# A change to a kernel

A Trainium2 kernel in Tile for eight cores. Each change is traced through the code before it is run; then its result is given, and at the end why.

## The inputs

From the reference program:

~~~python
kernel_name = 'mk_conv_seq_d2_conv_nhwc96_6575f0'
~~~

The reference program's inputs, by name, type and shape, before any split over the cores:

~~~text
x: bfloat16 [4, 128, 96, 96]
L0_conv_g_w: bfloat16 [64, 128]
L0_conv_g_b: bfloat16 [64]
L0_conv_theta_w: bfloat16 [64, 128]
L0_conv_theta_b: bfloat16 [64]
L0_conv_phi_w: bfloat16 [64, 128]
L0_conv_phi_b: bfloat16 [64]
L0_conv_W_w: bfloat16 [128, 64]
L0_conv_W_b: bfloat16 [128]
L0_conv_bn_gamma: bfloat16 [128]
L0_conv_bn_beta: bfloat16 [128]
L0_conv_bn_mean: bfloat16 [128]
L0_conv_bn_var: bfloat16 [128]
L1_conv_g_w: bfloat16 [64, 128]
L1_conv_g_b: bfloat16 [64]
L1_conv_theta_w: bfloat16 [64, 128]
L1_conv_theta_b: bfloat16 [64]
L1_conv_phi_w: bfloat16 [64, 128]
L1_conv_phi_b: bfloat16 [64]
L1_conv_W_w: bfloat16 [128, 64]
L1_conv_W_b: bfloat16 [128]
L1_conv_bn_gamma: bfloat16 [128]
L1_conv_bn_beta: bfloat16 [128]
L1_conv_bn_mean: bfloat16 [128]
L1_conv_bn_var: bfloat16 [128]
~~~

## The kernel

This version passes the check below.

~~~python
import concourse.bass as bass
import concourse.tile as tile
from concourse import mybir
from concourse.libnrt import (
    PhysicalAddress,
    get_dma_mask_from_physical,
    logical_to_physical_core_id,
)
from concourse.masks import make_identity
BF16 = mybir.dt.bfloat16
F32 = mybir.dt.float32
ALU = mybir.AluOpType
AX = mybir.AxisListType
ACTF = mybir.ActivationFunctionType
ENG = mybir.EngineType
C, CI, H, W = 128, 64, 96, 96
HQ = 48 * 96
SHIFT = 32.0
GW = 66
PIECES = [[0, 1, 2], [3, 4], [5, 6, 7, 8]]
PIECE_OF = {t: k for k, ts in enumerate(PIECES) for t in ts}
PIECE_W = [len(t) * (128 + GW) for t in PIECES]
HALF = [0, 0, 1, 0, 1, 0, 1, 0, 1]
CHUNKS = [[(512 * c, 512) for c in range(9)], [(512 * c, 512) for c in range(8)] + [(4096, 384), (4480, 128)]]
def input_shard_spec():
    return {}
def half_of(side, t):
    return 1 if (side == 1 and t == 0) else HALF[t]
def make_groups():
    seq = [(0, 0, 0, 0), (0, 1, 0, 0), (0, 0, 0, 1), (0, 0, 0, 2), (0, 1, 0, 1), (0, 1, 0, 2)]
    def add(l, chs, side, tiles):
        for ch in chs:
            seq.extend((l, ch, side, t) for t in tiles)
    for pr in ((3, 4), (5, 6), (7, 8)):
        add(0, (0, 1), 0, pr)
    add(0, (0, 1), 1, (0, 1, 2))
    for pr in ((3, 4), (5, 6), (7, 8)):
        add(0, (0, 1), 1, pr)
    def full(l, ch):
        add(l, (ch,), 0, range(1, 9))
        seq.extend([(l, ch, 0, 0), (l, ch, 1, 0)])
        add(l, (ch,), 1, range(1, 9))
    for ch in range(2, 9):
        full(0, ch)
    for ch in (0, 1):
        add(1, (ch,), 0, (1, 2, 3, 4, 0))
        add(1, (ch,), 1, (0, 1, 2, 3, 4))
    add(1, (0, 1), 0, range(5, 9))
    add(1, (0, 1), 1, range(5, 9))
    for ch in range(2, 8):
        full(1, ch)
    groups = [[[seq[0]]]]
    rest = seq[1:]
    groups += [[[v] for v in rest[i:i + 2]] for i in range(0, len(rest), 2)]
    for ch in (8, 9):
        lo = [(1, ch, 0, t) for t in (0, 1, 3, 5, 7)] + [(1, ch, 1, t) for t in (1, 3, 5, 7)]
        hi = [(1, ch, 1, t) for t in (0, 2, 4, 6, 8)] + [(1, ch, 0, t) for t in (2, 4, 6, 8)]
        per = 512 // CHUNKS[1][ch][1]
        groups += [[lo[j:j + per], hi[j:j + per]] for j in range(0, 9, per)]
    return groups
def kernel(tc, ins, outs):
    nc = tc.nc
    out = outs[0]
    x_in = ins["x"]
    all8 = [list(range(8))]
    with (
        tc.sbuf_pool(name="const", bufs=1) as cp,
        tc.sbuf_pool(name="work", bufs=2) as wp,
        tc.sbuf_pool(name="pp", bufs=22) as pp,
        tc.psum_pool(name="ps_s", bufs=2) as ps_s,
        tc.psum_pool(name="ps_acc", bufs=1) as ps_acc,
        tc.psum_pool(name="ps_m", bufs=2) as ps_m,
    ):
        xs = cp.tile([C, HQ], BF16, name="xs")
        ov = cp.tile([C, 8, HQ], BF16, name="ov")
        th = cp.tile([128, HQ], BF16, name="th")
        own = [[cp.tile([128, PIECE_W[k]], BF16, name=f"own{l}_{k}") for k in range(3)] for l in range(2)]
        rcv = [[cp.tile([128, PIECE_W[k]], BF16, name=f"rcv{l}_{k}") for k in range(3)] for l in range(2)]
        rca = [cp.tile([128, 128], BF16, name=f"rca{l}") for l in range(2)]
        phc = [[[cp.tile([128, len(PIECES[k]) * 128], BF16, name=f"phc{l}_{s}_{k}") for k in range(3)] for s in range(2)] for l in range(2)]
        rcps = cp.tile([128, 2, 10, 4], F32, name="rcps")
        negc = cp.tile([128, 1], F32, name="negc")
        warm = cp.tile([128, 1], F32, name="warm")
        ident = cp.tile([128, 128], BF16, name="ident")
        aa = [cp.tile([128, 128], BF16, name=f"aa{l}") for l in range(2)]
        zz = cp.tile([128, 512], BF16, name="zz")
        mhalf = cp.tile([128, 2], F32, name="mhalf")
        veps = cp.tile([128, 2], F32, name="veps")
        rstd = cp.tile([128, 2], F32, name="rstd")
        mean = [cp.tile([128, 1], F32, name=f"mean{l}") for l in range(2)]
        prm = []
        for l in range(2):
            prm.append({
                "tp": cp.tile([128, 128], BF16, name=f"tp{l}"),
                "gw": cp.tile([64, 128], BF16, name=f"gw{l}"),
                "tb": cp.tile([128, 1], BF16, name=f"tb{l}"),
                "ww": cp.tile([128, 64], BF16, name=f"ww{l}"),
                "gb": cp.tile([64, 1], BF16, name=f"gb{l}"),
                "bn": cp.tile([128, 5], BF16, name=f"bn{l}"),
                "wt": cp.tile([128, 384], BF16, name=f"wt{l}"),
                "tbf": cp.tile([128, 1], F32, name=f"tbf{l}"),
                "inv": cp.tile([128, 1], F32, name=f"inv{l}"),
                "wsc": cp.tile([128, 64], BF16, name=f"wsc{l}"),
                "wT": cp.tile([64, 128], BF16, name=f"wT{l}"),
                "dlt": cp.tile([128, 1], F32, name=f"dlt{l}"),
                "beff": cp.tile([128, 1], F32, name=f"beff{l}"),
            })
        def wload(eng, l):
            g = lambda n: ins[f"L{l}_conv_{n}"][:]
            eng.dma_start(out=prm[l]["tp"][0:64, :], in_=g("theta_w"))
            eng.dma_start(out=prm[l]["tp"][64:128, :], in_=g("phi_w"))
            eng.dma_start(out=prm[l]["gw"][:], in_=g("g_w"))
        def bload(eng, l):
            g = lambda n: ins[f"L{l}_conv_{n}"][:]
            for h in range(2):
                eng.dma_start(out=prm[l]["tb"][h * 64:(h + 1) * 64, :], in_=g("theta_b")[:, None])
        def eload(eng, l):
            g = lambda n: ins[f"L{l}_conv_{n}"][:]
            eng.dma_start(out=prm[l]["ww"][:], in_=g("W_w"))
            eng.dma_start(out=prm[l]["gb"][:], in_=g("g_b")[:, None])
            for j, nm in enumerate(["W_b", "bn_gamma", "bn_beta", "bn_mean", "bn_var"]):
                eng.dma_start(out=prm[l]["bn"][:, j:j + 1], in_=g(nm)[:, None])
        nc.vector.memset(zz[:], 0.0)
        g0 = lambda nm: ins[f"L0_conv_{nm}"][:]
        nc.gpsimd.dma_start(out=prm[0]["gw"][:], in_=g0("g_w"))
        make_identity(nc, ident[:])
        nc.scalar.dma_start(out=prm[0]["tp"][64:128, :], in_=g0("phi_w"))
        with tc.manual_schedule(engines={ENG.SP}):
            nc.sync.dma_start(out=prm[0]["tp"][0:64, :], in_=g0("theta_w"))
            for k in range(3):
                for arm in tc.SwitchCoreId([ENG.SP], n=128):
                    r = arm.logical % 8
                    src = x_in[r // 2, :, (r % 2) * 48 + 16 * k:(r % 2) * 48 + 16 * k + 16, :].rearrange("c h w -> c (h w)")
                    nc.sync.dma_start(out=xs[:, k * 1536:(k + 1) * 1536], in_=src)
                if k == 0:
                    bload(nc.sync, 0)
            eload(nc.sync, 0)
            wload(nc.sync, 1)
            bload(nc.sync, 1)
            eload(nc.sync, 1)
        nc.vector.memset(negc[:], -SHIFT)
        nc.vector.memset(rcps[:], 1.0)
        for l in range(2):
            for k in range(3):
                nc.gpsimd.memset(own[l][k][:, len(PIECES[k]) * 128:], 1.0)
        nc.gpsimd.memset(mhalf[:], -0.5)
        def m_tile(shape, dt, name):
            return ps_m.tile(shape, dt, name=name, tag="m")
        def prep_weights(l):
            d = prm[l]
            pt = m_tile([128, 192], BF16, "pt")
            nc.tensor.transpose(pt[:, 0:128], d["tp"][:], ident[:])
            nc.tensor.transpose(pt[:, 128:192], d["gw"][:], ident[0:64, 0:64])
            nc.vector.tensor_copy(d["wt"][:, 0:128], pt[:, 64:192])
            dup = lambda v: v.unsqueeze(1).to_broadcast([128, 2, 64])
            nc.vector.tensor_copy(d["wt"][:, 128:256].rearrange("p (a b) -> p a b", a=2), dup(pt[:, 64:128]))
            nc.vector.tensor_copy(d["wt"][:, 256:384].rearrange("p (a b) -> p a b", a=2), dup(pt[:, 0:64]))
            nc.vector.tensor_copy(d["tbf"][:], d["tb"][:])
        def prep_rstd():
            for l in range(2):
                nc.vector.tensor_scalar(out=veps[:, l:l + 1], in0=prm[l]["bn"][:, 4:5], scalar1=1e-5, scalar2=None, op0=ALU.add)
            nc.gpsimd.tensor_tensor(out=rstd[:], in0=veps[:], in1=mhalf[:], op=ALU.pow)
        def prep_bn(l):
            d = prm[l]
            bn = d["bn"]
            nc.vector.tensor_mul(d["inv"][:], rstd[:, l:l + 1], bn[:, 1:2])
            nc.vector.tensor_scalar(out=d["wsc"][:], in0=d["ww"][:], scalar1=d["inv"][:, 0:1], scalar2=None, op0=ALU.mult)
            nc.vector.tensor_sub(d["dlt"][:], bn[:, 0:1], bn[:, 3:4])
            nc.vector.scalar_tensor_tensor(out=d["beff"][:], in0=d["dlt"][:], scalar=d["inv"][:, 0:1], in1=bn[:, 2:3], op0=ALU.mult, op1=ALU.add)
            pw = m_tile([64, 128], BF16, "pw")
            nc.tensor.transpose(pw[:], d["wsc"][:], ident[:])
            nc.vector.tensor_copy(d["wT"][:], pw[:])
        def prep_bn2(l):
            d = prm[l]
            pb = m_tile([128, 1], F32, "pb")
            nc.tensor.matmul(pb[:], lhsT=d["wT"][:], rhs=d["gb"][:], start=True, stop=True)
            nc.vector.tensor_add(d["beff"][:], d["beff"][:], pb[:])
        def theta_mm(l, ch, ps):
            nc.tensor.matmul(ps, lhsT=prm[l]["wt"][:, 256:384], rhs=xs[:, ch * 512:(ch + 1) * 512], start=True, stop=True)
        def theta(l, ch):
            pth = m_tile([128, 512], F32, "pth")
            theta_mm(l, ch, pth[:])
            nc.vector.tensor_scalar(out=th[:, ch * 512:(ch + 1) * 512], in0=pth[:], scalar1=prm[l]["tbf"][:, 0:1], scalar2=None, op0=ALU.add)
        def pcol(t):
            k = PIECE_OF[t]
            return k, PIECES[k].index(t)
        def pool2(dst, ps):
            nc.vector.tensor_reduce(
                out=dst.rearrange("p (r j) -> p r j", j=16),
                in_=ps.rearrange("p (r a j b) -> p r j a b", a=2, b=2, j=16),
                axis=AX.XY, op=ALU.max)
        def conv_mm(l, t, ps, w0):
            rb, cg = divmod(t, 3)
            xt = xs[:].rearrange("c (h w) -> c h w", w=W)[:, rb * 16:(rb + 1) * 16, cg * 32:(cg + 1) * 32]
            nc.tensor.matmul(ps, lhsT=prm[l]["wt"][:, w0:w0 + 128], rhs=xt, start=True, stop=True)
        def conv_pool(l, t, ps):
            k, j = pcol(t)
            pool2(own[l][k][:, j * 128:(j + 1) * 128], ps)
        def conv(l, t, ps):
            conv_mm(l, t, ps, HALF[t] * 64)
            conv_pool(l, t, ps)
        def conv_a(l, ps):
            conv_mm(l, 0, ps, 128)
            conv_a_pool(l, ps)
        def conv_a_pool(l, ps):
            pool2(aa[l][:], ps)
            nc.vector.tensor_reduce(out=mean[l][:], in_=aa[l][:], axis=AX.X, op=ALU.add)
            sub(l, phc[l][0][0][0:64, 0:128], aa[l][0:64, :], 0, 64)
        def sub(l, dst, src, p0=0, p1=128):
            nc.vector.tensor_scalar(out=dst, in0=src, scalar1=128.0, scalar2=mean[l][p0:p1, 0:1], op0=ALU.mult, op1=ALU.subtract)
        def center(l, t0, t1):
            k, j0 = pcol(t0)
            _, j1 = pcol(t1)
            sl = slice(j0 * 128, (j1 + 1) * 128)
            sub(l, phc[l][0][k][:, sl], own[l][k][:, sl])
        def g_transpose(l, k, act=False):
            nt = len(PIECES[k])
            pgt = m_tile([128, nt, 64], F32, "pgt")
            for j, t in enumerate(PIECES[k]):
                gs = slice(64 - HALF[t] * 64, 128 - HALF[t] * 64)
                nc.tensor.matmul(pgt[:, j, :], lhsT=own[l][k][:, j * 128:(j + 1) * 128], rhs=ident[:, gs], start=True, stop=True)
            off = nt * 128
            gv = own[l][k][:, off:off + nt * GW].rearrange("p (n e) -> p n e", e=GW)
            if act:
                nc.scalar.activation(gv[:, :, 0:64], pgt[:], ACTF.Copy)
            else:
                nc.vector.tensor_copy(gv[:, :, 0:64], pgt[:])
        def gsl(l, side, t):
            k, j = pcol(t)
            off = len(PIECES[k]) * 128 + j * GW
            return (own if side == 0 else rcv)[l][k][:, off:off + 65]
        def phl(l, side, t):
            k, j = pcol(t)
            h = half_of(side, t)
            return phc[l][side][k][h * 64:(h + 1) * 64, j * 128:(j + 1) * 128]
        shared = [r[:] for rr in rcv for r in rr] + [r[:] for r in rca] + [ov[:]]
        with tc.collective(replica_groups=all8, shared_outs=shared, sems=16) as cc:
            def pair_mask(ps):
                return get_dma_mask_from_physical(ps, ps ^ 1)
            pair_bits = bin(get_dma_mask_from_physical(0, 1)).count("1")
            def exchange(l, k):
                sem = cc.sems[l * 3 + k]
                for arm in tc.SwitchCoreId([ENG.Pool], n=128):
                    ps = arm.pa.phys
                    pa = PhysicalAddress.from_phys(ps ^ 1)
                    kw = dict(remote_sem=sem, pid=pa.pnc, routing_id=pa.rid, dma_engine_mask=pair_mask(ps))
                    cc.remote_dma(rcv[l][k][:], own[l][k][:], **kw)
                    if k == 0:
                        cc.remote_dma(rca[l][64:128, :], own[l][0][0:64, 0:128], **kw)
            def receive(l, k):
                sem = cc.sems[l * 3 + k]
                acq = [rcv[l][k][:]] + ([rca[l][64:128, :]] if k == 0 else [])
                cc.wait_inc(sem, pair_bits * len(acq), acquire=acq)
                nt = len(PIECES[k])
                if k == 0:
                    sub(l, phc[l][1][0][64:128, 0:128], rca[l][64:128, :], 64, 128)
                c0 = 128 if k == 0 else 0
                sub(l, phc[l][1][k][:, c0:nt * 128], rcv[l][k][:, c0:nt * 128])
            def send_out(ch):
                sem = cc.sems[6 + ch]
                q0, qn = CHUNKS[1][ch]
                sl = slice(q0, q0 + qn)
                dst = out.rearrange("b c (t h) w -> c b t (h w)", t=2)
                src = ov[:].rearrange("p (b t) q -> p b t q", t=2)
                last = ch == 9
                for arm in tc.SwitchCoreId([ENG.Pool, ENG.SP] + [ENG.Activation] * last, n=256):
                    lg = arm.logical
                    base = lg - lg % 8
                    r = lg % 8
                    nid = arm.node_id_4 & 1
                    phys = [logical_to_physical_core_id(base + q, nid, trn_type="TRN2") for q in range(8)]
                    if r == 0:
                        tot = sum(bin(get_dma_mask_from_physical(phys[q], phys[0])).count("1") for q in range(1, 8))
                        cc.wait_inc(sem, tot, acquire=[ov[:, 1:8, sl]])
                        for t in range(2):
                            eng = nc.scalar if last and t else nc.sync
                            eng.dma_start(out=dst[:, :, t, sl], in_=src[:, :, t, sl])
                    else:
                        pa = PhysicalAddress.from_phys(phys[0])
                        cc.remote_dma(ov[:, r, sl], ov[:, 0, sl], remote_sem=sem, pid=pa.pnc, routing_id=pa.rid,
                                      dma_engine_mask=get_dma_mask_from_physical(phys[r], phys[0]))
            groups = make_groups()
            n = len(groups)
            s_ps, p_sb = {}, {}
            received = set()
            total = {}
            for g in groups:
                for b in g:
                    for v in b:
                        total[v[:2]] = total.get(v[:2], 0) + 1
            def ensure(i):
                if i >= n:
                    return
                for b in groups[i]:
                    for (l, ch, side, t) in b:
                        key = (l, PIECE_OF[t])
                        if side == 1 and key not in received:
                            received.add(key)
                            receive(*key)
            def width(g):
                return len(g[0]) * CHUNKS[g[0][0][0]][g[0][0][1]][1]
            def qk(i):
                g = groups[i]
                nb = 2
                s = ps_s.tile([128, nb, 512], F32, name=f"s{nb}", tag=f"s{nb}")
                s_ps[i] = s
                cols = max(len(b) for b in g)
                for c in range(cols):
                    for j, b in enumerate(g):
                        if c >= len(b):
                            continue
                        l, ch, side, t = b[c]
                        q0, qn = CHUNKS[l][ch]
                        h = half_of(side, t)
                        nc.tensor.matmul(s[:, j, c * qn:(c + 1) * qn], lhsT=phl(l, side, t),
                                         rhs=th[h * 64:(h + 1) * 64, q0:q0 + qn], start=True, stop=True)
            pvq = []
            def ex(i):
                g = groups[i]
                nb = 2
                w = width(g)
                p = pp.tile([128, nb, 512], BF16, name=f"p{nb}", tag=f"p{nb}")
                nc.scalar.activation(p[:, 0:len(g), 0:w], s_ps.pop(i)[:, 0:len(g), 0:w], ACTF.Exp, bias=-SHIFT, scale=1.0 / 128)
                for j, b in enumerate(g):
                    for c, v in enumerate(b):
                        pvq.append((v, p, j, c))
            accs, done, ys = {}, {}, {}
            tasks = []
            def pv(entry):
                (l, ch, side, t), p, j, c = entry
                q0, qn = CHUNKS[l][ch]
                key = (l, ch)
                if key not in accs:
                    accs[key] = [ps_acc.tile([128, 4, 65], F32, name=f"acc{h}", tag=f"acc{h}") for h in range(2)]
                    done[key] = 0
                acc = accs[key]
                k = done[key]
                done[key] += 1
                g1 = gsl(l, side, t)
                for qt in range(qn // 128):
                    for h in range(2):
                        nc.tensor.matmul(acc[h][:, qt, :], lhsT=p[h * 64:(h + 1) * 64, j, c * qn + qt * 128:c * qn + (qt + 1) * 128],
                                         rhs=g1[h * 64:(h + 1) * 64, :],
                                         start=(k == 0 and qt == 0), stop=(done[key] == total[key]),
                                         skip_group_check=True)
                return done[key] == total[key]
            def norm(l, ch):
                a0, a1 = accs[(l, ch)]
                nq = CHUNKS[l][ch][1] // 128
                t0 = wp.tile([128, 4, 65], F32, name="t0", tag="t0")
                nc.vector.tensor_copy(t0[:, 0:nq, :], a0[:, 0:nq, :])
                nc.vector.tensor_add(t0[:, 0:nq, :], t0[:, 0:nq, :], a1[:, 0:nq, :])
                r = rcps[:, l, ch, 0:nq]
                nc.vector.reciprocal(r, t0[:, 0:nq, 64])
                y = wp.tile([128, 4, 64], BF16, name="y", tag="y")
                nc.vector.tensor_mul(y[:, 0:nq, :], t0[:, 0:nq, 0:64], r.unsqueeze(2).to_broadcast([128, nq, 64]))
                ys[(l, ch)] = y
            def transp(l, ch):
                y = ys[(l, ch)]
                nq = CHUNKS[l][ch][1] // 128
                pt = m_tile([64, 4, 128], BF16, "pty")
                for qt in range(nq):
                    nc.tensor.transpose(pt[:, qt, :], y[:, qt, :], ident[:])
                yt = wp.tile([64, 512], BF16, name="yt", tag="yt")
                nc.vector.tensor_copy(yt[:, 0:nq * 128], pt[:, 0:nq, :].rearrange("p a b -> p (a b)"))
                ys[(l, ch)] = yt
            def wconv(l, ch):
                yt = ys.pop((l, ch))
                q0, qn = CHUNKS[l][ch]
                po = m_tile([128, 512], F32, "po")
                nc.tensor.matmul(po[:, 0:qn], lhsT=prm[l]["wT"][:], rhs=yt[:, 0:qn], start=True, stop=True)
                sl = slice(q0, q0 + qn)
                dst = xs[:, sl] if l == 0 else ov[:, 0, sl]
                nc.vector.scalar_tensor_tensor(out=dst, in0=po[:, 0:qn], scalar=prm[l]["beff"][:, 0:1], in1=xs[:, sl], op0=ALU.add, op1=ALU.add)
                if l == 1:
                    send_out(ch)
            def conv_task(t):
                conv(1, t, m_tile([128, 512], F32, "pph")[:])
                if t in (2, 4, 6, 8):
                    center(1, t - 1, t)
            def conv_a_task():
                conv_a(1, m_tile([128, 512], F32, "pph")[:])
            def g_task(k):
                g_transpose(1, k)
                exchange(1, k)
            def finish_chunk(l, ch, i):
                norm(l, ch)
                new = [(0, i + 2, lambda: transp(l, ch)), (0, i + 4, lambda: wconv(l, ch))]
                if l == 0:
                    if ch == 8:
                        for t in PIECES[2]:
                            new.append((0, i + 5, lambda t=t: conv_task(t)))
                        new.append((0, i + 8, lambda: g_task(2)))
                        new.append((1, i + 8, lambda: theta(1, ch)))
                    else:
                        new.append((1, i + 6, lambda: theta(1, ch)))
                        if ch == 2:
                            new.append((1, i + 6, conv_a_task))
                            new.append((1, i + 6, lambda: conv_task(0)))
                            new.append((1, i + 6, lambda: conv_task(1)))
                            new.append((1, i + 6, lambda: conv_task(2)))
                            new.append((1, i + 6, lambda: g_task(0)))
                        if ch == 5:
                            new.append((1, i + 6, lambda: conv_task(3)))
                            new.append((1, i + 6, lambda: conv_task(4)))
                            new.append((1, i + 6, lambda: g_task(1)))
                tasks.extend(new)
            def run_tasks(i, cap):
                for k in range(cap):
                    ready = [j for j, t in enumerate(tasks) if t[1] <= i]
                    if not ready:
                        return k
                    tasks.pop(min(ready, key=lambda j: (tasks[j][0], j)))[2]()
                return cap
            with tc.manual_schedule(engines={ENG.PE, ENG.Activation, ENG.DVE}):
                nc.scalar.activation(warm[:], negc[:], ACTF.Exp, bias=-SHIFT, scale=1.0)
                wz = [ps_s.tile([128, 2, 512], F32, name="s2", tag="s2") for _ in range(2)]
                for j in range(9):
                    nc.tensor.matmul(wz[j % 2][:, 0, :], lhsT=zz[:, 0:128], rhs=zz[:], start=True, stop=True)
                prep_weights(0)
                banks = {}
                nka = [0]
                def mm(t, tag):
                    if tag == "m":
                        ps = m_tile([128, 512], F32, "pka")
                    else:
                        ps = ps_acc.tile([128, 512], F32, name=f"k{tag}", tag=tag)
                    banks[t] = ps
                    if t == "a":
                        conv_mm(0, 0, ps[:], 128)
                    else:
                        conv_mm(0, t, ps[:], HALF[t] * 64)
                def pool(t):
                    if t == "a":
                        conv_a_pool(0, banks[t][:])
                    else:
                        conv_pool(0, t, banks[t][:])
                def theta_pe(ch):
                    ps = m_tile([128, 512], F32, "pth")
                    theta_mm(0, ch, ps[:])
                    banks["t", ch] = ps
                def theta_act(ch):
                    nc.scalar.activation(th[:, ch * 512:(ch + 1) * 512], banks["t", ch][:], ACTF.Identity, bias=prm[0]["tbf"][:], scale=1.0)
                def filler():
                    ps = m_tile([128, 512], F32, "fill")
                    nc.tensor.matmul(ps[:], lhsT=zz[:, 0:128], rhs=zz[:], start=True, stop=True)
                mm("a", "m")
                theta_pe(0)
                mm(1, "acc0")
                mm(2, "acc1")
                pool("a")
                mm(3, "m")
                theta_act(0)
                pool(1)
                center(0, 1, 1)
                qk(0)
                mm(0, "acc0")
                ex(0)
                theta_pe(1)
                theta_act(1)
                pool(2)
                center(0, 2, 2)
                qk(1)
                mm(4, "acc1")
                qk(2)
                pool(0)
                pool(3)
                mm(5, "m")
                ex(1)
                g_transpose(0, 0, act=True)
                exchange(0, 0)
                mm(6, "acc0")
                pool(4)
                center(0, 3, 4)
                qk(3)
                ex(2)
                mm(7, "acc1")
                pool(5)
                qk(4)
                ex(3)
                g_transpose(0, 1, act=True)
                exchange(0, 1)
                mm(8, "acc0")
                pool(6)
                center(0, 5, 6)
                qk(5)
                ex(4)
                pool(7)
                qk(6)
                pool(8)
                center(0, 7, 8)
                ex(5)
                qk(7)
                g_transpose(0, 2, act=True)
                exchange(0, 2)
                tasks.append((0, 6, prep_rstd))
                for ch in range(2, 9):
                    tasks.append((0.2 if ch == 2 else 1, 6, lambda ch=ch: theta(0, ch)))
                tasks.append((0, 10, lambda: prep_bn(0)))
                tasks.append((0, 12, lambda: prep_bn2(0)))
                tasks.append((0.5, 14, lambda: prep_weights(1)))
                tasks.append((0.5, 16, lambda: prep_bn(1)))
                tasks.append((0.5, 18, lambda: prep_bn2(1)))
                for i in range(6, n):
                    ex(i)
                    ensure(i + 3)
                    if i + 2 < n:
                        qk(i + 2)
                    budget = 3 * 512
                    fin = False
                    cur = None
                    k = 0
                    while budget > 0 and k < len(pvq) and not fin:
                        v = pvq[k][0]
                        if cur is None:
                            open_ = [c for c in accs if done[c] < total[c]]
                            cur = open_[0] if open_ else v[:2]
                        if v[:2] != cur:
                            k += 1
                            continue
                        budget -= CHUNKS[v[0]][v[1]][1]
                        fin = pv(pvq.pop(k))
                    if fin:
                        finish_chunk(cur[0], cur[1], i)
                    did = run_tasks(i, 1)
                    if budget >= 1024 and not did:
                        filler()
                i = n
                while pvq or tasks:
                    while pvq:
                        v = pvq[0][0]
                        if pv(pvq.pop(0)):
                            finish_chunk(v[0], v[1], i)
                            break
                    run_tasks(i + 100, 100)
~~~

## The check

Each version is built for the chip and then run in the instruction-level simulator with its race detector on. The run must end, and the outputs must be finite and agree with the reference within bounds. A version can fail by a data race, a semaphore race, a deadlock, NaN or inf, wrong values, a read of memory that it has not written, or a refusal by the build. The simulator fills memory that was never written with NaN and refuses most reads of bytes that still belong to an earlier tile. Tile gives a tile its slot at its first write; tiles of one tag take their slots in the order in which the code first writes them, while other ready work may be reordered; a deadlock over slots is found when the kernel is built. The race detector takes semaphore waits and drains, with what follows from them, as order. Queue order serves between TensorE's matmuls and transposes, except in the row-tile case below; on another engine it does not order a compute instruction's write after an earlier compute instruction's read, whatever the distance. It also counts as data races, when nothing orders them, two engines on one PSUM bank and 32-partition quadrant, reads included; two matmuls from different row tiles of one tiling mode into one bank and quadrant; and two Pool instructions in which different Q7 cores both read or both write the same 16 partitions, the cores being counted from each operand's start partition. A wait on an engine's compute instruction covers its earlier compute instructions. Most reads of SBUF or PSUM bytes last written under another tensor's name are refused, padding included.

## Change 1, to the kernel above

~~~diff
--- before.py
+++ after.py
@@ -22,6 +22,12 @@
 PIECE_W = [len(t) * (128 + GW) for t in PIECES]
 HALF = [0, 0, 1, 0, 1, 0, 1, 0, 1]
 CHUNKS = [[(512 * c, 512) for c in range(9)], [(512 * c, 512) for c in range(8)] + [(4096, 384), (4480, 128)]]
+SPLIT = [(0, 1), (0, 1, 2)]
+def part_of(v):
+    l, ch, side, t = v
+    if ch not in SPLIT[l]:
+        return (l, ch, 0)
+    return (l, ch, side if l == 0 else int(t >= 5))
 def input_shard_spec():
     return {}
 def half_of(side, t):
@@ -42,12 +48,12 @@
         add(l, (ch,), 1, range(1, 9))
     for ch in range(2, 9):
         full(0, ch)
-    for ch in (0, 1):
+    for ch in SPLIT[1]:
         add(1, (ch,), 0, (1, 2, 3, 4, 0))
         add(1, (ch,), 1, (0, 1, 2, 3, 4))
-    add(1, (0, 1), 0, range(5, 9))
-    add(1, (0, 1), 1, range(5, 9))
-    for ch in range(2, 8):
+    add(1, SPLIT[1], 0, range(5, 9))
+    add(1, SPLIT[1], 1, range(5, 9))
+    for ch in range(3, 8):
         full(1, ch)
     groups = [[[seq[0]]]]
     rest = seq[1:]
@@ -66,7 +72,7 @@
     with (
         tc.sbuf_pool(name="const", bufs=1) as cp,
         tc.sbuf_pool(name="work", bufs=2) as wp,
-        tc.sbuf_pool(name="pp", bufs=22) as pp,
+        tc.sbuf_pool(name="pp", bufs=16) as pp,
         tc.psum_pool(name="ps_s", bufs=2) as ps_s,
         tc.psum_pool(name="ps_acc", bufs=1) as ps_acc,
         tc.psum_pool(name="ps_m", bufs=2) as ps_m,
@@ -287,12 +293,16 @@
             for g in groups:
                 for b in g:
                     for v in b:
-                        total[v[:2]] = total.get(v[:2], 0) + 1
+                        total[part_of(v)] = total.get(part_of(v), 0) + 1
             def ensure(i):
                 if i >= n:
                     return
                 for b in groups[i]:
                     for (l, ch, side, t) in b:
+                        need = ("theta", l, CHUNKS[l][ch][0] // 512)
+                        late = [k for k, v in enumerate(tasks) if len(v) > 3 and v[3] == need]
+                        if late:
+                            tasks.pop(late[0])[2]()
                         key = (l, PIECE_OF[t])
                         if side == 1 and key not in received:
                             received.add(key)
@@ -329,7 +339,7 @@
             def pv(entry):
                 (l, ch, side, t), p, j, c = entry
                 q0, qn = CHUNKS[l][ch]
-                key = (l, ch)
+                key = part_of(entry[0])
                 if key not in accs:
                     accs[key] = [ps_acc.tile([128, 4, 65], F32, name=f"acc{h}", tag=f"acc{h}") for h in range(2)]
                     done[key] = 0
@@ -344,17 +354,29 @@
                                          start=(k == 0 and qt == 0), stop=(done[key] == total[key]),
                                          skip_group_check=True)
                 return done[key] == total[key]
-            def norm(l, ch):
-                a0, a1 = accs[(l, ch)]
+            parts = {}
+            def norm(key):
+                l, ch, seg = key
+                a0, a1 = accs[key]
                 nq = CHUNKS[l][ch][1] // 128
-                t0 = wp.tile([128, 4, 65], F32, name="t0", tag="t0")
-                nc.vector.tensor_copy(t0[:, 0:nq, :], a0[:, 0:nq, :])
+                if ch in SPLIT[l] and seg == 0:
+                    t0 = wp.tile([128, 4, 65], F32, name="part", tag="part", bufs=3)
+                    parts[l, ch] = t0
+                else:
+                    t0 = wp.tile([128, 4, 65], F32, name="t0", tag="t0")
+                if (l, ch) in parts and seg == 1:
+                    nc.vector.tensor_add(t0[:], parts[l, ch][:], a0[:])
+                else:
+                    nc.vector.tensor_copy(t0[:, 0:nq, :], a0[:, 0:nq, :])
                 nc.vector.tensor_add(t0[:, 0:nq, :], t0[:, 0:nq, :], a1[:, 0:nq, :])
+                if ch in SPLIT[l] and seg == 0:
+                    return False
                 r = rcps[:, l, ch, 0:nq]
                 nc.vector.reciprocal(r, t0[:, 0:nq, 64])
                 y = wp.tile([128, 4, 64], BF16, name="y", tag="y")
                 nc.vector.tensor_mul(y[:, 0:nq, :], t0[:, 0:nq, 0:64], r.unsqueeze(2).to_broadcast([128, nq, 64]))
                 ys[(l, ch)] = y
+                return True
             def transp(l, ch):
                 y = ys[(l, ch)]
                 nq = CHUNKS[l][ch][1] // 128
@@ -383,17 +405,21 @@
             def g_task(k):
                 g_transpose(1, k)
                 exchange(1, k)
-            def finish_chunk(l, ch, i):
-                norm(l, ch)
-                new = [(0, i + 2, lambda: transp(l, ch)), (0, i + 4, lambda: wconv(l, ch))]
+            def finish_chunk(key, i):
+                if not norm(key):
+                    return
+                l, ch, _ = key
+                lag = (1, 2) if (l, ch) == (1, 8) else (2, 4)
+                pr = -1 if (l, ch) == (0, 8) else 0
+                new = [(pr, i + lag[0], lambda: transp(l, ch)), (pr, i + lag[1], lambda: wconv(l, ch))]
                 if l == 0:
                     if ch == 8:
                         for t in PIECES[2]:
-                            new.append((0, i + 5, lambda t=t: conv_task(t)))
-                        new.append((0, i + 8, lambda: g_task(2)))
-                        new.append((1, i + 8, lambda: theta(1, ch)))
+                            new.append((-1, i + 5, lambda t=t: conv_task(t)))
+                        new.append((-1, i + 8, lambda: g_task(2)))
+                        new.append((1, i + 8, lambda: theta(1, ch), ("theta", 1, ch)))
                     else:
-                        new.append((1, i + 6, lambda: theta(1, ch)))
+                        new.append((1, i + 6, lambda: theta(1, ch), ("theta", 1, ch)))
                         if ch == 2:
                             new.append((1, i + 6, conv_a_task))
                             new.append((1, i + 6, lambda: conv_task(0)))
@@ -473,6 +499,7 @@
                 pool(4)
                 center(0, 3, 4)
                 qk(3)
+                filler()
                 ex(2)
                 mm(7, "acc1")
                 pool(5)
@@ -487,15 +514,18 @@
                 ex(4)
                 pool(7)
                 qk(6)
+                filler()
                 pool(8)
                 center(0, 7, 8)
+                g_transpose(0, 2)
+                exchange(0, 2)
+                filler()
                 ex(5)
                 qk(7)
-                g_transpose(0, 2, act=True)
-                exchange(0, 2)
+                filler()
                 tasks.append((0, 6, prep_rstd))
                 for ch in range(2, 9):
-                    tasks.append((0.2 if ch == 2 else 1, 6, lambda ch=ch: theta(0, ch)))
+                    tasks.append((0.2 if ch == 2 else 1, 6, lambda ch=ch: theta(0, ch), ("theta", 0, ch)))
                 tasks.append((0, 10, lambda: prep_bn(0)))
                 tasks.append((0, 12, lambda: prep_bn2(0)))
                 tasks.append((0.5, 14, lambda: prep_weights(1)))
@@ -506,7 +536,10 @@
                     ensure(i + 3)
                     if i + 2 < n:
                         qk(i + 2)
-                    budget = 3 * 512
+                    backlog = len(pvq) > 4
+                    budget = (3 if backlog and i % 2 == 0 else 2) * 512
+                    if i >= n - 4:
+                        budget = 8 * 512
                     fin = False
                     cur = None
                     k = 0
@@ -514,22 +547,22 @@
                         v = pvq[k][0]
                         if cur is None:
                             open_ = [c for c in accs if done[c] < total[c]]
-                            cur = open_[0] if open_ else v[:2]
-                        if v[:2] != cur:
+                            cur = open_[0] if open_ else part_of(v)
+                        if part_of(v) != cur:
                             k += 1
                             continue
                         budget -= CHUNKS[v[0]][v[1]][1]
                         fin = pv(pvq.pop(k))
                     if fin:
-                        finish_chunk(cur[0], cur[1], i)
-                    did = run_tasks(i, 1)
-                    if budget >= 1024 and not did:
+                        finish_chunk(cur, i)
+                    did = run_tasks(i, 0 if backlog and i % 2 == 0 and not any(t[0] < 0 for t in tasks) else 1)
+                    if budget >= 512 and not did:
                         filler()
                 i = n
                 while pvq or tasks:
                     while pvq:
                         v = pvq[0][0]
                         if pv(pvq.pop(0)):
-                            finish_chunk(v[0], v[1], i)
+                            finish_chunk(part_of(v), i)
                             break
                     run_tasks(i + 100, 100)
~~~

### Trace

1. The diff in order.
   - `SPLIT`, `part_of`: an accumulation is keyed (l, ch, seg). The seg is the side for layer 0 ch 0, 1, and `t >= 5` for layer 1 ch 0, 1, 2.
   - `make_groups`: layer 1 ch 2 joins the split set; the full chunks become `range(3, 8)`.
   - Pool `pp`: 22 to 16 slots.
   - `total`, `pv`, main loop and tail use part keys.
   - `ensure`: runs a still-queued theta task early.
   - `norm`: new tag `part` (bufs=3, [128,4,65] F32), added back at seg 1.
   - `finish_chunk`: returns early for seg 0; new priorities and lags.
   - Prologue: fillers in tag `m`; `g_transpose(0, 2)` moves earlier and its copy goes to DVE.
   - Main loop: budget of 3 or 2 entries (`8 * 512` from `i >= n - 4`), task cap 0 or 1, filler threshold 512.

2. Sequence numbers. Layer 0 split chunks take 0..35, ch 2..8 take 36..161, and layer 1 split chunks take 162..215: three runs of ten (162..191), then side 0 tiles 5..8 at 192..203, then side 1 tiles 5..8 at 204..215. Ch 3..7 take 216..305. Entry s lies in group ceil(s/2), so iteration i has entries up to 2i. Ch 8 and 9 add 9 + 3 groups, so n = 166.

3. Do 16 `pp` slots deadlock? `ex(i)` needs a free slot among the 16, while PE holds `qk(i+2)`, which waits on `ex(i)`, ahead of later `pv` calls. So it is enough that every entry of group g is popped by iteration g+15.
   - i=6: 0,2,3; i=7: 6,7; i=8: 10,11,14; i=9: 15 completes (0,0,0).
   - i=10..13: 1,4,5 / 8,9 / 12,13,16 / 17 completes (0,1,0). Entry 1 (group 1) goes at 10, limit 16.
   - i=14..17 complete (0,0,1); i=18..21 complete (0,1,1); ch 2 ends at 28 with entry 53.
   - After that `len(pvq)` hovers at 4 or 5. Ch 3 ends at 37, ch 4 at 46, ch 5 at 55, ch 6 at 64, ch 7 at 73, ch 8 at 82.
   - Layer 1: (1,0,0) ends at 87, (1,1,0) at 92, (1,2,0) at 97. Part (1,0,1) takes 192..195 at 98 and 99, stalls until 204 arrives at 102, and ends at 104. Entry 196 (group 98) goes at 105, entry 200 (group 100) at 109, entry 215 at 112. Entry 216 (group 108) goes at 113.
   The largest lag is about nine groups, below 16, so no cycle arises here.

4. Does an accumulator pair get reopened while open? `open_` picks any key with `done < total`; a new pair is allocated only when none is open, and `norm` has already been emitted by `finish_chunk`. In the tail, `pvq` is popped in order, and ch 8 entries precede ch 9. For these accumulator pairs the single slots of `acc0` and `acc1` therefore always have their DVE readers queued beforehand. Each part starts with `k == 0 and qt == 0`, whose flag clears the has_written bits of its own bank, as the Trainium skill's PSUM page describes; the two acc tiles are in separate banks.

5. `part` slots. Writers in order are (0,0), (0,1), (1,0), (1,1), (1,2). The fourth takes the slot of (0,0), last read at i=17; the fifth that of (0,1), last read at 21. Three live at once at 97 fit bufs=3. At seg 1, `tensor_add(t0, parts, a0)` has one PSUM input, and all of these chunks have nq = 4, so the unsliced shapes are fully written. Sums stay F32.

6. Do layer 1 operands exist before `qk` reads them? Ch 8 of layer 0 ends at 82: `transp` at 84, `wconv` at 86, `conv_task` 5..8 at 87..90, `g_task(2)` at 91. A negative priority keeps the cap at 1 in these iterations. The first use, entry 192 in group 96, is emitted by `qk(96)` at iteration 94, after `center(1, 7, 8)` at 90. Side 1 entry 204 (group 102) calls `receive(1, 2)` at 99, after the exchange. For `center(1, 7, 8)` and the exchange the margin is three iterations or more.

7. Earlier tasks, with cap 0 on even backlog iterations: `prep_rstd` 7, theta ch 2 at 9, `prep_bn(0)` 11, `prep_bn2(0)` 13, `prep_weights(1)` 15, `prep_bn(1)` 17, `transp(0,0)` 19, `wconv(0,0)` 21, `transp(0,1)` 23, `wconv(0,1)` 25. The order of `wT` and `beff` before `wconv` holds. Theta ch 2 is needed by `qk(18)` at 16. Theta ch 3 is needed by group 27, which `ensure(27)` runs at 24, before `qk(27)` at 25.
   Conv tasks for layer 1 tiles 0..2 become ready at 34, after `wconv(0, 2)` at 32. Tiles 3 and 4 become ready at 61, after `wconv(0, 5)`; their first `qk` is near 80.

8. Can `ensure` run a theta too early, or miss one? `("theta", 1, ch)` is queued when layer 0 ch finishes. For ch 8, `4096 // 512` and `4480 // 512` both give 8; the use at group 154 is far past 86. `theta(0, ch)` precedes `qk` of that chunk, hence precedes `wconv(0, ch)` rewriting `xs`. Lambdas bind `ch` per `finish_chunk` call.

9. `y` with two slots when layer 1 parts finish at 104, 108, 112: `transp(1,0)` runs at 107 and `wconv` at 109, `transp(1,1)` at 111. The third `y` at 112 needs the slot freed by 107. That closes.

10. Prologue slots of tag `m` (two): pt, pka a, pth0, pka 3, pth1, pka 5, pgt 0, fill, pgt 1, fill, pgt 2, fill, fill. The first filler needs the slot of pka 5 or that of pgt 0; pka 5 is released by `pool(5)`, which the code writes later. Is that a cycle? `pool(5)` on DVE needs `mm(5)`, already ahead on PE, and follows only `pool(4)` and `center(0, 3, 4)`; neither waits on that filler. The filler just delays PE. The remaining fillers take slots whose readers do not depend on them.

11. The moved `g_transpose(0, 2)` follows `pool(8)`, so tiles 5..8 of `own[0][2]` are written; the Pool memset filled the ones columns. The DVE copy reads PSUM legally and writes bf16 to SBUF. `exchange(0, 2)` follows it, and `receive(0, 2)` comes at i=11 for entry 28. Semaphore counts are unaltered. SBUF falls by 12 KiB for `pp` and grows by about 3 KiB.

12. Weighing. The riskiest accesses are `qk(96)` reading `phc[1][0][2]`, closed by the -1 priority that puts `center(1, 7, 8)` at 90, and the `pp` ring, closed by the nine-group lag. The remaining doubt is in the slot scheduling of the filler in step 10. The forecast is a pass.

Verdict before the run: it passes the check (chance of passing: 83 in 100).

### Result

The version passed the check.

## Why change 1 passed

A near version read memory that it had not written, or went out of bounds:

~~~text
concourse.bass_interp.WorkerFailure: Worker process crashed during simulation: 1 (exit code 1), 2 (exit code 1), 3 (exit code 1), 4 (exit code 1), 5 (exit code 1), 6 (exit code 1), 7 (exit code 1), 8 (exit code 1)
Worker 1 raised RuntimeError: Attempt to read data for sbuf tensor th_114 (id: 8) accessed memory that's uninitialized
(The other workers' errors are in this exception's `raised`, and on stderr.)
~~~

From that version to this one (the hunks that bear on the fault; 10 others are left out):

~~~diff
--- before.py
+++ after.py
@@ -294,4 +300,8 @@
                 for b in groups[i]:
                     for (l, ch, side, t) in b:
+                        need = ("theta", l, CHUNKS[l][ch][0] // 512)
+                        late = [k for k, v in enumerate(tasks) if len(v) > 3 and v[3] == need]
+                        if late:
+                            tasks.pop(late[0])[2]()
                         key = (l, PIECE_OF[t])
                         if side == 1 and key not in received:
@@ -501,5 +526,5 @@
                 tasks.append((0, 6, prep_rstd))
                 for ch in range(2, 9):
-                    tasks.append((0.2 if ch == 2 else 1, 6, lambda ch=ch: theta(0, ch)))
+                    tasks.append((0.2 if ch == 2 else 1, 6, lambda ch=ch: theta(0, ch), ("theta", 0, ch)))
                 tasks.append((0, 10, lambda: prep_bn(0)))
                 tasks.append((0, 12, lambda: prep_bn2(0)))
@@ -512,5 +537,5 @@
                     if i + 2 < n:
                         qk(i + 2)
-                    backlog = len(pvq) > 5
+                    backlog = len(pvq) > 4
                     budget = (3 if backlog and i % 2 == 0 else 2) * 512
                     if i >= n - 4:
@@ -530,6 +555,6 @@
                         fin = pv(pvq.pop(k))
                     if fin:
-                        finish_chunk(cur[0], cur[1], i)
-                    did = run_tasks(i, 0 if backlog and i % 2 == 0 else 1)
+                        finish_chunk(cur, i)
+                    did = run_tasks(i, 0 if backlog and i % 2 == 0 and not any(t[0] < 0 for t in tasks) else 1)
                     if budget >= 512 and not did:
                         filler()
~~~

The place most easily broken is `qk` reading `th` before the chunk's `theta(0, ch)` has written it. From chunk 3 on those thetas are queue entries of priority 1 (chunk 2's has 0.2), behind the preparation, `transp` and `wconv`, and `run_tasks(i, 0 if backlog and i % 2 == 0 ...)` skips even iterations while there is a backlog.

In this version the odd turns 7 to 25 all go to other work or theta 2. Chunk 3 begins with entry 54 in group 27, whose `qk(27)` is issued at i=25, before that turn's `run_tasks`. `ensure(i + 3)` sees it at i=24: `need` matches the key `("theta", 0, 3)`, and `tasks.pop(late[0])[2]()` issues the theta first.

The near version has neither the key nor the pop. By hand count its odd turns 7 to 23 carry `prep_rstd`, theta 2, `prep_bn(0)`, `prep_bn2(0)`, `prep_weights(1)`, `prep_bn(1)`, `transp(0,0)`, `wconv(0,0)`, `prep_bn2(1)`. Theta 3 therefore comes at i=25, just after `qk(27)`. The message names `th_114` as uninitialized; that its columns are chunk 3's is likely. A layer 1 theta cannot be meant, since layer 0 would already have filled those columns.

The deciding rule, from the message and the check, is that a read needs an earlier-issued write.

On a chip. No chip run of this version is shown, and a pass in the simulator leaves that open.

The trace in hindsight. The forecast was right. Step 7 decided it: theta 3 is needed by group 27, and `ensure(27)` runs it at i=24, ahead of `qk(27)` at 25. It does not say that the ordinary queue would have been too late, and step 12 ranks `qk(96)` and the `pp` ring higher, though the near version broke at `th`. The recounts of steps 2, 3, 5, 6 and 9 agree: 166 groups, parts ending at 9, 13, 17 and 21, center at 90 against `qk(96)` at 94, and a largest lag of nine groups against 16 slots. The pass settles the doubt in step 10 about the first filler's slot.

To carry over. When a change rations how many queued tasks run per iteration, count the turns until each producer that a fixed schedule consumes, and look for a line that forces a late producer out before its reader is issued.
